# A change to a kernel

A Trainium2 kernel in Tile. Each change is traced through the code before it is run; then its result is given, and at the end why.

## The inputs

From the reference program:

~~~python
kernel_name = 'mk_seq_preln_d1_jaxref_r4_da95c1'
_drawn_inputs = setup_inputs
def setup_inputs(seed: int=0):
    np.random.seed(seed)
    _w = jnp.asarray
    def _L0_attn_setup():
        import jax, jax.numpy as jnp
        import numpy as np
        B, S, D = (4, 512, 256)
        key = jax.random.key(seed)
        k1, k2, k3, k4 = jax.random.split(key, 4)
        x = jax.random.normal(k1, (B, S, D), dtype=jnp.float32)
        Qw = jax.random.normal(k2, (D, D), dtype=jnp.float32) / 40
        Kw = jax.random.normal(k3, (D, D), dtype=jnp.float32) / 40
        Vw = jax.random.normal(k4, (D, D), dtype=jnp.float32) / 40
        return {'x': x, 'Qw': Qw, 'Kw': Kw, 'Vw': Vw}
    _L0_attn_in = _L0_attn_setup()
    def _L0_ffn_setup():
        import jax, jax.numpy as jnp
        import numpy as np
        D_IN, D_H, D_OUT = (256, 256, 256)
        D_MOE = 1024
        N_EXPERTS = 8
        TOP_K = 2
        key = jax.random.key(seed)
        ks = jax.random.split(key, 10)
        s = lambda d: 1.0 / np.sqrt(d)
        x = jax.random.normal(ks[0], (2, 512, D_IN), dtype=jnp.float32)
        W_in = jax.random.normal(ks[1], (D_IN, D_H), dtype=jnp.float32) * s(D_IN)
        b_in = jnp.zeros((D_H,), jnp.float32)
        W_gate = jax.random.normal(ks[2], (D_H, N_EXPERTS), dtype=jnp.float32) * s(D_H)
        b_gate = jnp.zeros((N_EXPERTS,), jnp.float32)
        W1 = jax.random.normal(ks[3], (N_EXPERTS, D_H, D_MOE), dtype=jnp.float32) * s(D_H)
        b1 = jnp.zeros((N_EXPERTS, D_MOE), jnp.float32)
        W2 = jax.random.normal(ks[4], (N_EXPERTS, D_MOE, D_H), dtype=jnp.float32) * s(D_MOE)
        b2 = jnp.zeros((N_EXPERTS, D_H), jnp.float32)
        W_out = jax.random.normal(ks[5], (D_H, D_OUT), dtype=jnp.float32) * s(D_H)
        b_out = jnp.zeros((D_OUT,), jnp.float32)
        return {'x': x, 'W_in': W_in, 'b_in': b_in, 'W_gate': W_gate, 'b_gate': b_gate, 'W1': W1, 'b1': b1, 'W2': W2, 'b2': b2, 'W_out': W_out, 'b_out': b_out}
    _L0_ffn_in = _L0_ffn_setup()
    _d = {'L0_attn_x': _L0_attn_in['x'], 'L0_attn_Qw': _L0_attn_in['Qw'], 'L0_attn_Kw': _L0_attn_in['Kw'], 'L0_attn_Vw': _L0_attn_in['Vw'], 'L0_ffn_W_in': _L0_ffn_in['W_in'], 'L0_ffn_b_in': _L0_ffn_in['b_in'], 'L0_ffn_W_gate': _L0_ffn_in['W_gate'], 'L0_ffn_b_gate': _L0_ffn_in['b_gate'], 'L0_ffn_W1': _L0_ffn_in['W1'], 'L0_ffn_b1': _L0_ffn_in['b1'], 'L0_ffn_W2': _L0_ffn_in['W2'], 'L0_ffn_b2': _L0_ffn_in['b2'], 'L0_ffn_W_out': _L0_ffn_in['W_out'], 'L0_ffn_b_out': _L0_ffn_in['b_out']}
    _x0 = _d['L0_attn_x']
    _d['L0_attn_x'] = jax.random.normal(jax.random.fold_in(jax.random.key(seed), 1), (1, 4096, 256), dtype=_x0.dtype)
    del _x0
    return _d
def setup_inputs(seed=0):
    import zlib
    import numpy as np
    out = dict(_drawn_inputs(seed))
    spreads = {'L0_ffn_b_in': (0.0, 0.1),
     'L0_ffn_b_gate': (0.0, 0.1),
     'L0_ffn_b1': (0.0, 0.1),
     'L0_ffn_b2': (0.0, 0.1),
     'L0_ffn_b_out': (0.0, 0.1)}
    factors = {}
    for name, (base, spread) in spreads.items():
        noise = np.random.default_rng([zlib.crc32(name.encode()), seed]).standard_normal(out[name].shape)
        drawn = base * np.exp(spread * noise) if base else spread * noise
        out[name] = jnp.asarray(drawn.astype(out[name].dtype))
    for name, factor in factors.items():
        out[name] = (out[name] * factor).astype(out[name].dtype)
    return out
~~~

## The kernel

This version passes the check below.

~~~python
from contextlib import ExitStack
import concourse.bass as bass
import concourse.tile as tile
from concourse import mybir
from concourse.bass import ds, ts
from concourse.masks import make_identity, make_upper_triangular
from concourse._compat import with_exitstack
F32 = mybir.dt.float32
I32 = mybir.dt.int32
AF = mybir.ActivationFunctionType
ALU = mybir.AluOpType
AX = mybir.AxisListType
SP = mybir.EngineType.SP
P = 128
EPS = 1e-5
MASKED = -1e38
TB = 512
QB = 256
NS = 24
SB = 256
TOPK = 2
USUAL = 36
@with_exitstack
def preln_attention_moe_kernel(
    ctx: ExitStack,
    tc: tile.TileContext,
    x: bass.AP,
    Qw: bass.AP,
    Kw: bass.AP,
    Vw: bass.AP,
    W_in: bass.AP,
    b_in: bass.AP,
    W_gate: bass.AP,
    b_gate: bass.AP,
    W1: bass.AP,
    b1: bass.AP,
    W2: bass.AP,
    b2: bass.AP,
    W_out: bass.AP,
    b_out: bass.AP,
    out: bass.AP,
):
    nc = tc.nc
    _, S, D = x.shape
    NE, _, FF = W1.shape
    NT = S // P
    NB = S // TB
    TPB = TB // P
    ND = D // P
    NF = FF // P
    QSCALE = 1.0 / D**0.5
    R = S + SB
    NBLK = (TOPK * S - NE) // SB + NE
    NONE = TOPK * S
    SU = SB // P
    xs = x.rearrange("o (b t p) d -> (o b) p t d", t=TPB, p=P)
    outs = out.rearrange("o (n p) d -> (o n) p d", p=P)
    const = ctx.enter_context(tc.tile_pool(name="const", bufs=1))
    stream = ctx.enter_context(tc.tile_pool(name="stream", bufs=1))
    dram = ctx.enter_context(tc.tile_pool(name="dram", bufs=1, space=bass.MemoryType.DRAM))
    psum = ctx.enter_context(tc.tile_pool(name="psum", bufs=1, space=bass.MemoryType.PSUM))
    def ps_mm(name):
        return psum.tile([P, TB], F32, tag="mm", name=name, bufs=4)
    def ps_tr(name):
        return psum.tile([P, TB], F32, tag="tr", name=name, bufs=2)
    def ps_o(name):
        return psum.tile([P, TB], F32, tag="o", name=name, bufs=2)
    rows = dram.tile([S + P, D], F32, name="rows")
    slots = dram.tile([NE * R, 1], I32, name="slots")
    bias1 = dram.tile([NE * P, NF], F32, name="bias1")
    parts = dram.tile([TOPK * S, D], F32, name="parts")
    xb = [stream.tile([P, TPB, D], F32, tag=f"x{b}", name=f"x{b}") for b in range(NB)]
    def load_square(w, name):
        t = const.tile([P, ND, w.shape[1]], F32, tag=name, name=name)
        nc.sync.dma_start(out=t, in_=w.rearrange("(c p) e -> p c e", p=P))
        return t
    def load_row(v, name):
        t = const.tile([P, v.shape[0]], F32, tag=name, name=name)
        nc.sync.dma_start(out=t, in_=v.partition_broadcast(P))
        return t
    kw_sb = load_square(Kw, "kw")
    qw_sb = load_square(Qw, "qw")
    for j in range(TPB):
        nc.sync.dma_start(out=xb[0][:, j, :], in_=xs[0][:, j, :])
    vw_sb = load_square(Vw, "vw")
    for b in range(1, NB):
        nc.sync.dma_start(out=xb[b], in_=xs[b])
    DG = D + NE
    win_sb = const.tile([P, ND, DG], F32, tag="win", name="win")
    nc.sync.dma_start(out=win_sb[:, :, :D], in_=W_in.rearrange("(c p) e -> p c e", p=P))
    wgate_sb = load_square(W_gate, "wgate")
    wout_sb = load_square(W_out, "wout")
    bgate_bc = load_row(b_gate, "bgate")
    bin_bc = load_row(b_in, "bin")
    bout_bc = load_row(b_out, "bout")
    NBR = NE * NF + ND
    brows = const.tile([NBR, P], F32, tag="brows", name="brows")
    nc.sync.dma_start(out=brows[: NE * NF, :], in_=b1.rearrange("e (f p) -> (e f) p", p=P))
    nc.sync.dma_start(out=brows[NE * NF :, :], in_=b_in.rearrange("(c p) -> c p", p=P))
    ident = const.tile([P, P], F32, tag="ident", name="ident")
    make_identity(nc, ident)
    mask = const.tile([P, P], F32, tag="mask", name="mask")
    nc.gpsimd.memset(mask, 0.0)
    nc.gpsimd.affine_select(
        out=mask,
        in_=mask,
        compare_op=ALU.is_ge,
        fill=MASKED,
        base=0,
        pattern=[[1, P]],
        channel_multiplier=-1,
    )
    ones = const.tile([P, P], F32, tag="ones", name="ones")
    nc.gpsimd.memset(ones, 1.0)
    half = const.tile([P, NT], F32, tag="half", name="half")
    nc.gpsimd.memset(half, -0.5)
    def prepare_biases():
        ptb = ps_tr("pbias")
        nc.tensor.transpose(ptb[:, :NBR], brows, ident[:NBR, :NBR])
        biasT = const.tile([P, NBR], F32, tag="biasT", name="biasT")
        nc.vector.tensor_copy(biasT, ptb[:, :NBR])
        nc.sync.dma_start(
            out=bias1.rearrange("(e p) f -> p e f", p=P),
            in_=biasT[:, : NE * NF].rearrange("p (e f) -> p e f", f=NF),
        )
        winT = attn.tile([P, ND, D], F32, tag="s", name="winT", bufs=NS)
        for k in range(ND):
            pt = ps_tr(f"pwin{k}")
            for c in range(ND):
                nc.tensor.transpose(pt[:, ts(c, P)], win_sb[:, c, ts(k, P)], ident)
            nc.vector.tensor_copy(winT[:, k, :], pt[:, :D])
        for c in range(ND):
            pg = ps_o(f"pwg{c}")
            for k in range(ND):
                nc.tensor.matmul(
                    pg[:, :NE],
                    lhsT=winT[:, k, ts(c, P)],
                    rhs=wgate_sb[:, k, :],
                    start=(k == 0),
                    stop=(k == ND - 1),
                )
            nc.vector.tensor_copy(win_sb[:, c, D:], pg[:, :NE])
        binc = attn.tile([P, ND, P], F32, tag="s", name="binc", bufs=NS)
        nc.vector.tensor_copy(
            binc, biasT[:, NE * NF :].unsqueeze(2).to_broadcast([P, ND, P])
        )
        pg = ps_o("pbg")
        for k in range(ND):
            nc.tensor.matmul(
                pg[:, :NE],
                lhsT=binc[:, k, :],
                rhs=wgate_sb[:, k, :],
                start=(k == 0),
                stop=(k == ND - 1),
            )
        nc.vector.tensor_tensor(bgate_bc, pg[:, :NE], bgate_bc, ALU.add)
    stats = ctx.enter_context(tc.tile_pool(name="stats", bufs=4))
    lns = [
        tuple(
            const.tile([P, NT, w], F32, tag=f"ln{k}{s}", name=f"ln{k}{s}")
            for s, w in (("mv", 2), ("rstd", 1), ("shift", 1))
        )
        for k in range(2)
    ]
    def ln_stats(k, t):
        st = stats.tile([P, 6], F32, tag="bn", name=f"bn{k}_{t}")
        nc.vector.bn_stats(out=st, in_=xb[t // TPB][:, t % TPB, :])
        nc.vector.bn_aggr(out=lns[k][0][:, t, :], in_=st)
    def ln_finish(k, s):
        mv, rstd, shift = lns[k]
        nc.gpsimd.tensor_scalar_add(rstd[:, s, 0], mv[:, s, 1], EPS)
        nc.gpsimd.tensor_tensor(rstd[:, s, 0], rstd[:, s, 0], half[:, s], ALU.pow)
        nc.vector.scalar_tensor_tensor(
            shift[:, s, :], mv[:, s, 0:1], -1.0, rstd[:, s, :], ALU.mult, ALU.mult
        )
    def ln_rows(k, b, pool):
        ln_finish(k, ts(b, TPB))
        _, rstd, shift = lns[k]
        zs = []
        for j in range(TPB):
            t = b * TPB + j
            z = pool.tile([P, D], F32, tag=f"z{k}", name=f"z{k}_{t}", bufs=TPB)
            nc.vector.tensor_scalar(
                z, xb[b][:, j, :], rstd[:, t, :], shift[:, t, :], ALU.mult, ALU.add
            )
            zs.append(z)
        return zs
    def turn(k, b, zs, zT):
        for c in range(ND):
            pt = ps_tr(f"pz{k}_{b}_{c}")
            for j in range(TPB):
                nc.tensor.transpose(pt[:, ts(j, P)], zs[j][:, ts(c, P)], ident)
            nc.vector.tensor_copy(zT[:, c, :], pt)
    share = [const.tile([P, NT], F32, tag=f"share{k}", name=f"share{k}") for k in range(TOPK)]
    seen = const.tile([P, NE], F32, tag="seen0", name="seen0")
    nc.gpsimd.memset(seen, 0.0)
    def enter(b, zs, pool):
        zT = pool.tile([P, ND, TB], F32, tag="z1T", name=f"z1T{b}", bufs=1)
        turn(1, b, zs, zT)
        hr = pool.tile([P, TPB, D], F32, tag="hr", name=f"hr{b}", bufs=1)
        lg = pool.tile([P, TPB, NE], F32, tag="lg", name=f"lg{b}", bufs=2)
        for j in range(TPB):
            ph = ps_mm(f"ph{b}_{j}")
            for c in range(ND):
                nc.tensor.matmul(
                    ph[:, :DG],
                    lhsT=zT[:, c, ts(j, P)],
                    rhs=win_sb[:, c, :],
                    start=(c == 0),
                    stop=(c == ND - 1),
                )
            nc.vector.tensor_tensor(lg[:, j, :], ph[:, D:DG], bgate_bc, ALU.add)
            nc.vector.tensor_tensor(hr[:, j, :], ph[:, :D], bin_bc, ALU.add)
        nc.sync.dma_start(
            out=rows[ts(b, TB), :].rearrange("(t p) d -> p t d", p=P), in_=hr
        )
        return lg
    def route(b, lg, seen, pool):
        def small(name, w=1):
            return pool.tile([P, TPB, w], F32, tag=name, name=f"{name}{b}", bufs=2)
        def wide(a):
            return a.to_broadcast([P, TPB, NE])
        top = [small(f"top{k}") for k in range(TOPK)]
        hot = [small(f"hot{k}", NE) for k in range(TOPK)]
        prob, best = small("prob", NE), small("best")
        nc.vector.tensor_reduce(best, lg, AX.X, ALU.max)
        nc.vector.tensor_tensor(lg, lg, wide(best), ALU.subtract)
        nc.scalar.activation(prob, lg, AF.Exp)
        left = prob
        for k in range(TOPK):
            nc.vector.tensor_reduce(top[k], left, AX.X, ALU.max)
            nc.vector.tensor_tensor(hot[k], left, wide(top[k]), ALU.is_equal)
            nc.vector.tensor_tensor(hot[k], hot[k], rank, ALU.mult)
            nc.vector.tensor_reduce(best, hot[k], AX.X, ALU.max)
            nc.vector.tensor_tensor(hot[k], hot[k], wide(best), ALU.is_equal)
            if k == 0:
                left = small("left", NE)
                nc.vector.scalar_tensor_tensor(left, hot[0], -2.0, prob, ALU.mult, ALU.add)
        both = small("both", NE)
        nc.vector.tensor_tensor(both, hot[0], hot[1], ALU.add)
        past = small("past", NE)
        nc.vector.tensor_copy(past[:, 0, :], seen)
        for j in range(1, TPB):
            nc.vector.tensor_tensor(past[:, j, :], past[:, j - 1, :], both[:, j - 1, :], ALU.add)
        now = const.tile([P, NE], F32, tag=f"seen{b + 1}", name=f"seen{b + 1}")
        nc.vector.tensor_tensor(now, past[:, TPB - 1, :], both[:, TPB - 1, :], ALU.add)
        pk = ps_o(f"pk{b}")
        pkv = pk[:, : TPB * NE]
        nc.tensor.matmul(
            pkv, lhsT=before, rhs=both.rearrange("p t e -> p (t e)"), start=True, stop=False
        )
        nc.tensor.matmul(
            pkv, lhsT=ones, rhs=past.rearrange("p t e -> p (t e)"), start=False, stop=True
        )
        place = small("place", NE)
        nc.vector.tensor_tensor(
            place, pkv.rearrange("p (t e) -> p t e", e=NE), first, ALU.add
        )
        for k in range(TOPK):
            nc.vector.tensor_tensor(hot[k], hot[k], place, ALU.mult)
            at, ati = small(f"at{k}"), pool.tile(
                [P, TPB], I32, tag=f"ati{k}", name=f"ati{k}_{b}", bufs=2
            )
            nc.vector.tensor_reduce(at, hot[k], AX.X, ALU.add)
            nc.vector.tensor_copy(ati, at[:, :, 0])
            for j in range(TPB):
                put = nc.gpsimd.indirect_dma_start(
                    out=slots,
                    out_offset=bass.IndirectOffsetOnAxis(ap=ati[:, j : j + 1], axis=0),
                    in_=assign[:, b * TPB + j, k : k + 1],
                    in_offset=None,
                )
                tc.declare_no_dep(put.ins, group="slots", reason="slots are distinct")
                tc.add_to_no_dep_group("slots", put.ins)
        tot = small("tot")
        nc.vector.tensor_tensor(tot, top[0], top[1], ALU.add)
        nc.vector.reciprocal(tot, tot)
        for k in range(TOPK):
            nc.vector.tensor_tensor(
                share[k][:, ts(b, TPB)], top[k][:, :, 0], tot[:, :, 0], ALU.mult
            )
        nc.gpsimd.tensor_tensor(
            xb[b], xb[b], bout_bc.unsqueeze(1).to_broadcast([P, TPB, D]), ALU.add
        )
        return now
    with tc.tile_pool(name="attn", bufs=1) as attn:
        zT = [attn.tile([P, ND, TB], F32, tag=f"zT{b}", name=f"zT{b}") for b in range(NB)]
        vb = [attn.tile([P, TPB, D + 1], F32, tag=f"v{b}", name=f"v{b}") for b in range(NB)]
        qk_sb = attn.tile([P, ND, D], F32, tag="qk", name="qk")
        qT = {}
        def prepare_scores():
            wT = {}
            for name, w in (("qwT", qw_sb), ("kwT", kw_sb)):
                wT[name] = attn.tile([P, ND, D], F32, tag=name, name=name)
                pt = ps_tr(f"p{name}")
                for h in range(ND):
                    for c in range(ND):
                        nc.tensor.transpose(pt[:, ts(h * ND + c, P)], w[:, c, ts(h, P)], ident)
                nc.vector.tensor_copy(wT[name].rearrange("p h d -> p (h d)"), pt)
            for c in range(ND):
                pp = ps_mm(f"pqk{c}")
                for h in range(ND):
                    nc.tensor.matmul(
                        pp[:, :D],
                        lhsT=wT["qwT"][:, h, ts(c, P)],
                        rhs=wT["kwT"][:, h, :],
                        start=(h == 0),
                        stop=(h == ND - 1),
                    )
                nc.vector.tensor_scalar_mul(qk_sb[:, c, :], pp[:, :D], QSCALE)
        def rows0(b):
            for t in range(b * TPB, (b + 1) * TPB):
                ln_stats(0, t)
            return ln_rows(0, b, attn)
        def project(b):
            qT[b] = attn.tile([P, ND, TB], F32, tag="qT", name=f"qT{b}", bufs=2)
            for o in range(ND):
                pp = ps_mm(f"pq{b}_{o}")
                for c in range(ND):
                    nc.tensor.matmul(
                        pp,
                        lhsT=qk_sb[:, c, ts(o, P)],
                        rhs=zT[b][:, c, :],
                        start=(c == 0),
                        stop=(c == ND - 1),
                    )
                nc.vector.tensor_copy(qT[b][:, o, :], pp)
            nc.gpsimd.memset(vb[b][:, :, D : D + 1], 1.0)
            for j in range(TPB):
                pv = ps_o(f"pv{b}_{j}")
                for c in range(ND):
                    nc.tensor.matmul(
                        pv[:, :D],
                        lhsT=zT[b][:, c, ts(j, P)],
                        rhs=vw_sb[:, c, :],
                        start=(c == 0),
                        stop=(c == ND - 1),
                    )
                nc.scalar.copy(vb[b][:, j, :D], pv[:, :D])
        KU = QB // P
        QPB = TB // QB
        def scores(g):
            b, q = divmod(g, QPB)
            ss, mx = [], None
            top = attn.tile([P, QB], F32, tag="top", name=f"top{g}", bufs=2)
            for c in range(g + 1):
                ps = ps_mm(f"ps{g}_{c}")
                s = attn.tile([P, KU, QB], F32, tag="s", name=f"s{g}_{c}", bufs=NS)
                ss.append(s)
                for u in range(KU):
                    kt = c * KU + u
                    lo = u * P if c == g else 0
                    for d in range(ND):
                        nc.tensor.matmul(
                            ps[:, u * QB + lo : (u + 1) * QB],
                            lhsT=zT[kt // TPB][:, d, ts(kt % TPB, P)],
                            rhs=qT[b][:, d, q * QB + lo : (q + 1) * QB],
                            start=(d == 0),
                            stop=(d == ND - 1),
                        )
                flat = s.rearrange("p u q -> p (u q)")
                if c < g:
                    nc.scalar.copy(flat, ps)
                    if c == 0:
                        mx = flat
                    else:
                        old = mx
                        mx = attn.tile([P, TB], F32, tag="mx", name=f"mx{g}_{c}", bufs=2)
                        nc.vector.tensor_tensor(mx, ps, old, ALU.max)
                    continue
                for u in range(KU):
                    on = slice(u * P, (u + 1) * P)
                    nc.vector.tensor_tensor(
                        s[:, u, on], ps[:, u * QB + u * P : u * QB + (u + 1) * P], mask, ALU.add
                    )
                    if u + 1 < KU:
                        nc.scalar.copy(s[:, u, (u + 1) * P :], ps[:, u * QB + (u + 1) * P : (u + 1) * QB])
                if mx is None:
                    nc.vector.tensor_copy(top, s[:, 0, :])
                else:
                    nc.vector.tensor_tensor(top, mx[:, :QB], mx[:, QB:], ALU.max)
                    nc.vector.tensor_tensor(top, top, s[:, 0, :], ALU.max)
                for u in range(1, KU):
                    nc.vector.tensor_tensor(
                        top[:, u * P :], top[:, u * P :], s[:, u, u * P :], ALU.max
                    )
            pt = ps_tr(f"pt{g}")
            for u in range(KU):
                nc.tensor.transpose(pt[:, ts(u, P)], top[:, ts(u, P)], ident)
            m = attn.tile([P, KU], F32, tag="m", name=f"m{g}", bufs=2)
            nc.vector.tensor_reduce(
                m, pt[:, :QB].rearrange("p (u k) -> p u k", k=P), AX.X, ALU.max
            )
            dg = attn.tile([P, KU, P], F32, tag="dg", name=f"dg{g}", bufs=2)
            for u in range(KU):
                nc.vector.tensor_scalar_mul(dg[:, u, :], ident, m[:, u : u + 1])
            pm = ps_tr(f"pmax{g}")
            nc.tensor.matmul(
                pm[:, :QB],
                lhsT=ones,
                rhs=dg.rearrange("p u k -> p (u k)"),
                start=True,
                stop=True,
            )
            for c in range(g + 1):
                s = ss[c]
                if c < g:
                    nc.vector.tensor_tensor(
                        s, s, pm[:, :QB].unsqueeze(1).to_broadcast([P, KU, QB]), ALU.subtract
                    )
                    nc.scalar.activation(s, s, AF.Exp)
                    continue
                for u in range(KU):
                    nc.vector.tensor_tensor(
                        s[:, u, u * P :], s[:, u, u * P :], pm[:, u * P : QB], ALU.subtract
                    )
                    nc.scalar.activation(s[:, u, u * P :], s[:, u, u * P :], AF.Exp)
            return ss
        def attend(g, ss):
            po = [ps_o(f"po{g}_{u}") for u in range(KU)]
            for c in range(g + 1):
                for k in range(KU):
                    kt = c * KU + k
                    for u in range(k if c == g else 0, KU):
                        nc.tensor.matmul(
                            po[u][:, : D + 1],
                            lhsT=ss[c][:, k, ts(u, P)],
                            rhs=vb[kt // TPB][:, kt % TPB, :],
                            start=(kt == 0),
                            stop=(kt == g * KU + u),
                        )
            for u in range(KU):
                t = g * KU + u
                rinv = attn.tile([P, 1], F32, tag="rinv", name=f"rinv{t}", bufs=4)
                nc.vector.reciprocal(rinv, po[u][:, D : D + 1])
                xt = xb[t // TPB][:, t % TPB, :]
                nc.vector.scalar_tensor_tensor(
                    xt, po[u][:, :D], rinv, xt, ALU.mult, ALU.add
                )
                ln_stats(1, t)
        prepare_scores()
        turn(0, 0, rows0(0), zT[0])
        project(0)
        ahead = rows0(1)
        before = const.tile([P, P], F32, tag="before", name="before")
        make_upper_triangular(nc, before, 1.0, diag=False)
        rank = const.tile([P, TPB, NE], F32, tag="rank", name="rank")
        first = const.tile([P, TPB, NE], F32, tag="first", name="first")
        number = const.tile([P, NE], F32, tag="number", name="number")
        for e in range(NE):
            nc.gpsimd.memset(rank[:, :, e : e + 1], float(NE - e))
            nc.gpsimd.memset(first[:, :, e : e + 1], float(e * R))
            nc.gpsimd.memset(number[:, e : e + 1], float(e))
        blocks = const.tile([P, NBLK], F32, tag="blocks", name="blocks")
        nc.gpsimd.iota(
            blocks, [[1, NBLK]], base=0, channel_multiplier=0, allow_small_or_imprecise_dtypes=True
        )
        assign = const.tile([P, NT, TOPK], I32, tag="assign", name="assign")
        nc.gpsimd.iota(assign, [[TOPK * P, NT], [1, TOPK]], base=0, channel_multiplier=TOPK)
        empty = attn.tile([P, NE * R // P], I32, tag="s", name="empty", bufs=NS)
        nc.gpsimd.memset(empty, NONE)
        nc.sync.dma_start(out=slots.rearrange("(p n) o -> p (n o)", p=P), in_=empty)
        zero = attn.tile([P, D], F32, tag="s", name="zero", bufs=NS)
        nc.gpsimd.memset(zero, 0.0)
        nc.sync.dma_start(out=rows[S:, :], in_=zero)
        prepare_biases()
        row = scores(0)
        rows1 = None
        for g in range(NT // KU):
            b, q = divmod(g, QPB)
            nxt = None
            if q == 0 and b + 1 < NB:
                turn(0, b + 1, ahead, zT[b + 1])
            if g + 1 < NT // KU:
                nxt = scores(g + 1)
            if q == 0 and b + 1 < NB:
                project(b + 1)
            lg = None
            if rows1 is not None:
                lg = enter(b - 1, rows1, attn)
                rows1 = None
            if q == QPB - 1 and b + 2 < NB:
                ahead = rows0(b + 2)
            attend(g, row)
            row = nxt
            if lg is not None:
                seen = route(b - 1, lg, seen, attn)
            if q == QPB - 1:
                rows1 = ln_rows(1, b, attn)
        seen = route(NB - 1, enter(NB - 1, rows1, attn), seen, attn)
    pn = ps_o("pn")
    nc.tensor.matmul(pn[:, :NE], lhsT=ones, rhs=seen, start=True, stop=True)
    count = const.tile([P, NE], I32, tag="count", name="count")
    nc.vector.tensor_scalar_add(count, pn[:, :NE], float(SB - 1))
    nc.vector.tensor_single_scalar(count, count, SB.bit_length() - 1, ALU.arith_shift_right)
    need = const.tile([P, NE], F32, tag="need", name="need")
    nc.vector.tensor_copy(need, count)
    upto = const.tile([P, NE], F32, tag="upto", name="upto")
    nc.vector.tensor_tensor_scan(upto, ones[:, :NE], need, 0.0, ALU.mult, ALU.add)
    start = const.tile([P, NE], F32, tag="start", name="start")
    nc.vector.tensor_tensor(start, upto, need, ALU.subtract)
    def table(name, *w, dt=F32):
        return const.tile([P, NBLK, *w], dt, tag=name, name=name)
    def over_blocks(a):
        return a.unsqueeze(1).to_broadcast([P, NBLK, NE])
    grid = table("grid", NE)
    nc.vector.tensor_tensor(
        grid, over_blocks(upto), blocks.unsqueeze(2).to_broadcast([P, NBLK, NE]), ALU.is_le
    )
    whose, base = table("whose", 1), table("base", 1)
    nc.vector.tensor_reduce(whose, grid, AX.X, ALU.add)
    nc.vector.tensor_scalar_min(whose, whose, float(NE - 1))
    nc.vector.tensor_tensor(
        grid, over_blocks(number), whose.to_broadcast([P, NBLK, NE]), ALU.is_equal
    )
    nc.vector.tensor_tensor(grid, grid, over_blocks(start), ALU.mult)
    nc.vector.tensor_reduce(base, grid, AX.X, ALU.add)
    nc.vector.tensor_tensor(base, blocks.unsqueeze(2), base, ALU.subtract)
    nc.vector.tensor_scalar(base, base, float(S // SB), float(SB), ALU.min, ALU.mult)
    nc.vector.scalar_tensor_tensor(base, whose, float(R), base, ALU.mult, ALU.add)
    total = const.tile([P, 1], I32, tag="total", name="total")
    nc.vector.tensor_copy(total, upto[:, NE - 1 :])
    whose_i, base_i = table("whose_i", dt=I32), table("base_i", dt=I32)
    nc.vector.tensor_copy(whose_i, whose[:, :, 0])
    nc.vector.tensor_copy(base_i, base[:, :, 0])
    moe = ctx.enter_context(tc.tile_pool(name="moe", bufs=1))
    sure = "whose and base are clamped when they are computed"
    def fetch(n):
        e = nc.values_load(
            whose_i[:1, n : n + 1],
            engines=[SP],
            min_val=0,
            max_val=NE - 1,
            skip_runtime_bounds_check_because=sure,
        )
        at = nc.values_load(
            base_i[:1, n : n + 1],
            engines=[SP],
            min_val=0,
            max_val=NE * R - SB,
            skip_runtime_bounds_check_because=sure,
        )
        slot = const.tile([P, SU], I32, tag="slot", name=f"slot{n}", bufs=4)
        nc.sync.dma_start(
            out=slot, in_=slots[ds(at, SB), :].rearrange("(p u) o -> p (u o)", u=SU)
        )
        token = const.tile([P, SU], I32, tag="token", name=f"token{n}", bufs=4)
        nc.vector.tensor_single_scalar(token, slot, 1, ALU.arith_shift_right)
        h = moe.tile([P, SU, D], F32, tag="h", name=f"h{n}", bufs=3)
        for u in range(SU):
            nc.gpsimd.indirect_dma_start(
                out=h[:, u, :],
                out_offset=None,
                in_=rows,
                in_offset=bass.IndirectOffsetOnAxis(ap=token[:, u : u + 1], axis=0),
            )
        w1 = moe.tile([P, ND, FF], F32, tag="w1", name=f"w1_{n}", bufs=3)
        nc.sync.dma_start(out=w1, in_=W1[ds(e, 1)].rearrange("o (c p) f -> p (o c) f", p=P))
        w2 = moe.tile([P, NF, D], F32, tag="w2", name=f"w2_{n}", bufs=3)
        nc.sync.dma_start(out=w2, in_=W2[ds(e, 1)].rearrange("o (f p) d -> p (o f) d", p=P))
        c1 = moe.tile([P, NF], F32, tag="c1", name=f"c1_{n}", bufs=3)
        nc.sync.dma_start(out=c1, in_=bias1[ds(e * P, P), :])
        c2 = moe.tile([P, D], F32, tag="c2", name=f"c2_{n}", bufs=3)
        nc.sync.dma_start(out=c2, in_=b2[ds(e, 1), :].to_broadcast([P, D]))
        return slot, h, w1, w2, c1, c2
    def hidden(n, got):
        _, h, w1, _, c1, _ = got
        hT = moe.tile([P, ND, SB], F32, tag="hT", name=f"hT{n}", bufs=2)
        pt = ps_tr(f"pt{n}")
        for c in range(ND):
            for u in range(SU):
                nc.tensor.transpose(pt[:, ts(c * SU + u, P)], h[:, u, ts(c, P)], ident)
        nc.vector.tensor_copy(hT.rearrange("p c s -> p (c s)"), pt)
        mid = moe.tile([P, NF, SB], F32, tag="mid", name=f"mid{n}", bufs=2)
        for f in range(NF):
            pm = ps_mm(f"pm{n}_{f}")
            for c in range(ND):
                nc.tensor.matmul(
                    pm[:, :SB],
                    lhsT=w1[:, c, ts(f, P)],
                    rhs=hT[:, c, :],
                    start=(c == 0),
                    stop=(c == ND - 1),
                )
            nc.scalar.activation(mid[:, f, :], pm[:, :SB], AF.Relu, bias=c1[:, f : f + 1])
        return mid
    def contribute(n, got, mid):
        slot, _, _, w2, _, c2 = got
        pe = ps_o(f"pe{n}")
        for u in range(SU):
            for f in range(NF):
                nc.tensor.matmul(
                    pe[:, ts(u, D)],
                    lhsT=mid[:, f, ts(u, P)],
                    rhs=w2[:, f, :],
                    start=(f == 0),
                    stop=(f == NF - 1),
                )
        for u in range(SU):
            y = moe.tile([P, D], F32, tag="y", name=f"y{n}_{u}", bufs=6)
            nc.vector.tensor_tensor(y, pe[:, ts(u, D)], c2, ALU.add)
            put = nc.gpsimd.indirect_dma_start(
                out=parts,
                out_offset=bass.IndirectOffsetOnAxis(ap=slot[:, u : u + 1], axis=0),
                in_=y,
                in_offset=None,
                bounds_check=NONE - 1,
                oob_is_err=False,
            )
            tc.declare_no_dep(put.ins, group="parts", reason="assignments are distinct")
            tc.add_to_no_dep_group("parts", put.ins)
    def work(lo, hi):
        got = {n: fetch(n) for n in range(lo, min(lo + 2, hi))}
        mid = hidden(lo, got[lo])
        for n in range(lo, hi):
            if n + 2 < hi:
                got[n + 2] = fetch(n + 2)
            following = hidden(n + 1, got[n + 1]) if n + 1 < hi else None
            contribute(n, got.pop(n), mid)
            mid = following
    blocks_needed = nc.values_load(
        total[:1, :1],
        min_val=0,
        max_val=NBLK,
        skip_runtime_bounds_check_because="the sum of the experts' blocks",
    )
    work(0, USUAL)
    with tc.If(blocks_needed > USUAL):
        work(USUAL, NBLK)
    yps = []
    for b in range(NB):
        yp = moe.tile([P, TPB, TOPK, D], F32, tag=f"w{b % 2 + 1}", name=f"yp{b}", bufs=3)
        got = parts[ts(b, TB * TOPK), :].rearrange("(t p k) d -> p t k d", p=P, k=TOPK)
        for j in range(0, TPB, 1 if b == 0 else TPB):
            on = slice(j, j + (1 if b == 0 else TPB))
            nc.sync.dma_start(out=yp[:, on], in_=got[:, on])
        yps.append(yp)
    def gather(b):
        yp = yps[b]
        acc = moe.tile([P, TPB, D], F32, tag="acc", name=f"acc{b}", bufs=2)
        for j in range(TPB):
            t = b * TPB + j
            nc.scalar.mul(acc[:, j, :], yp[:, j, 0, :], share[0][:, t : t + 1])
            nc.vector.scalar_tensor_tensor(
                acc[:, j, :],
                yp[:, j, 1, :],
                share[1][:, t : t + 1],
                acc[:, j, :],
                ALU.mult,
                ALU.add,
            )
        aT = moe.tile([P, ND, TB], F32, tag="aT", name=f"aT{b}", bufs=2)
        pts = [ps_tr(f"pa{b}_{c}") for c in range(ND)]
        for j in range(TPB):
            for c in range(ND):
                nc.tensor.transpose(pts[c][:, ts(j, P)], acc[:, j, ts(c, P)], ident)
        for c in range(ND):
            nc.scalar.copy(aT[:, c, :], pts[c])
        return aT
    def leave(b, aT):
        ot = moe.tile([P, TPB, D], F32, tag="ot", name=f"ot{b}", bufs=3)
        for j in range(TPB):
            pf = ps_mm(f"pf{b}_{j}")
            for c in range(ND):
                nc.tensor.matmul(
                    pf[:, :D],
                    lhsT=aT[:, c, ts(j, P)],
                    rhs=wout_sb[:, c, :],
                    start=(c == 0),
                    stop=(c == ND - 1),
                )
            nc.vector.tensor_tensor(ot[:, j, :], pf[:, :D], xb[b][:, j, :], ALU.add)
            if b == NB - 1:
                nc.sync.dma_start(out=outs[b * TPB + j], in_=ot[:, j, :])
        if b < NB - 1:
            nc.sync.dma_start(
                out=outs[b * TPB : (b + 1) * TPB].rearrange("t p d -> p t d"), in_=ot
            )
    aT = gather(0)
    for b in range(NB):
        following = gather(b + 1) if b + 1 < NB else None
        leave(b, aT)
        aT = following
_INS = [
    "L0_attn_x", "L0_attn_Qw", "L0_attn_Kw", "L0_attn_Vw",
    "L0_ffn_W_in", "L0_ffn_b_in", "L0_ffn_W_gate", "L0_ffn_b_gate",
    "L0_ffn_W1", "L0_ffn_b1", "L0_ffn_W2", "L0_ffn_b2", "L0_ffn_W_out", "L0_ffn_b_out",
]
_OUTS = [((1, 4096, 256), "float32")]
def kernel(**inputs):
    import numpy as _np
    import concourse.bacc as _bacc
    import concourse.tile as _tile
    from concourse import mybir as _mybir
    from concourse.bass_utils import run_bass_kernel_spmd as _run
    nc = _bacc.Bacc("TRN2", target_bir_lowering=False, num_devices=1)
    arrays, args = {}, []
    for name in _INS:
        a = _np.ascontiguousarray(inputs[name])
        arrays[f"in_{name}_dram"] = a
        args.append(nc.dram_tensor(f"in_{name}_dram", a.shape, _mybir.dt.from_np(a.dtype), kind="ExternalInput").ap())
    for i, (shape, dtype) in enumerate(_OUTS):
        dt = _mybir.dt.from_np(_np.dtype(dtype))
        args.append(nc.dram_tensor(f"out_{i}_dram", shape, dt, kind="ExternalOutput").ap())
    with _tile.TileContext(nc) as tc:
        preln_attention_moe_kernel(tc, *args)
    r = _run(nc, [arrays], core_ids=[0])
    got = tuple(r.results[0][f"out_{i}_dram"] for i in range(len(_OUTS)))
    return got[0]
~~~

## The check

Each version is built for the chip and then run in the instruction-level simulator with its race detector on. The run must end, and the outputs must be finite and agree with the reference within bounds. A version can fail by a data race, a semaphore race, a deadlock, NaN or inf, wrong values, a read of memory that it has not written, or a refusal by the build. The simulator fills memory that was never written with NaN and refuses most reads of bytes that still belong to an earlier tile. Tile gives a tile its slot at its first write; tiles of one tag take their slots in the order in which the code first writes them, while other ready work may be reordered; a deadlock over slots is found when the kernel is built. The race detector takes semaphore waits and drains, with what follows from them, as order. Queue order serves between TensorE's matmuls and transposes, except in the row-tile case below; on another engine it does not order a compute instruction's write after an earlier compute instruction's read, whatever the distance. It also counts as data races, when nothing orders them, two engines on one PSUM bank and 32-partition quadrant, reads included; two matmuls from different row tiles of one tiling mode into one bank and quadrant; and two Pool instructions in which different Q7 cores both read or both write the same 16 partitions, the cores being counted from each operand's start partition. A wait on an engine's compute instruction covers its earlier compute instructions. Most reads of SBUF or PSUM bytes last written under another tensor's name are refused, padding included.

## Change 1, to the kernel above

~~~diff
--- before.py
+++ after.py
@@ -166,16 +166,17 @@
         st = stats.tile([P, 6], F32, tag="bn", name=f"bn{k}_{t}")
         nc.vector.bn_stats(out=st, in_=xb[t // TPB][:, t % TPB, :])
         nc.vector.bn_aggr(out=lns[k][0][:, t, :], in_=st)
-    def ln_finish(k, s):
-        mv, rstd, shift = lns[k]
+    def ln_rstd(k, b):
+        s = ts(b, TPB)
+        mv, rstd, _ = lns[k]
         nc.gpsimd.tensor_scalar_add(rstd[:, s, 0], mv[:, s, 1], EPS)
         nc.gpsimd.tensor_tensor(rstd[:, s, 0], rstd[:, s, 0], half[:, s], ALU.pow)
+    def ln_rows(k, b, pool):
+        s = ts(b, TPB)
+        mv, rstd, shift = lns[k]
         nc.vector.scalar_tensor_tensor(
             shift[:, s, :], mv[:, s, 0:1], -1.0, rstd[:, s, :], ALU.mult, ALU.mult
         )
-    def ln_rows(k, b, pool):
-        ln_finish(k, ts(b, TPB))
-        _, rstd, shift = lns[k]
         zs = []
         for j in range(TPB):
             t = b * TPB + j
@@ -308,10 +309,10 @@
                         stop=(h == ND - 1),
                     )
                 nc.vector.tensor_scalar_mul(qk_sb[:, c, :], pp[:, :D], QSCALE)
-        def rows0(b):
+        def stats0(b):
             for t in range(b * TPB, (b + 1) * TPB):
                 ln_stats(0, t)
-            return ln_rows(0, b, attn)
+            ln_rstd(0, b)
         def project(b):
             qT[b] = attn.tile([P, ND, TB], F32, tag="qT", name=f"qT{b}", bufs=2)
             for o in range(ND):
@@ -439,9 +440,10 @@
                 )
                 ln_stats(1, t)
         prepare_scores()
-        turn(0, 0, rows0(0), zT[0])
+        stats0(0)
+        turn(0, 0, ln_rows(0, 0, attn), zT[0])
         project(0)
-        ahead = rows0(1)
+        stats0(1)
         before = const.tile([P, P], F32, tag="before", name="before")
         make_upper_triangular(nc, before, 1.0, diag=False)
         rank = const.tile([P, TPB, NE], F32, tag="rank", name="rank")
@@ -468,24 +470,25 @@
         rows1 = None
         for g in range(NT // KU):
             b, q = divmod(g, QPB)
-            nxt = None
-            if q == 0 and b + 1 < NB:
-                turn(0, b + 1, ahead, zT[b + 1])
-            if g + 1 < NT // KU:
-                nxt = scores(g + 1)
-            if q == 0 and b + 1 < NB:
-                project(b + 1)
+            nxt = scores(g + 1) if g + 1 < NT // KU else None
+            coming = q == 0 and b + 1 < NB
+            if coming:
+                ahead = ln_rows(0, b + 1, attn)
             lg = None
             if rows1 is not None:
                 lg = enter(b - 1, rows1, attn)
                 rows1 = None
-            if q == QPB - 1 and b + 2 < NB:
-                ahead = rows0(b + 2)
+            if coming:
+                turn(0, b + 1, ahead, zT[b + 1])
+                project(b + 1)
             attend(g, row)
             row = nxt
             if lg is not None:
                 seen = route(b - 1, lg, seen, attn)
             if q == QPB - 1:
+                ln_rstd(1, b)
+                if b + 2 < NB:
+                    stats0(b + 2)
                 rows1 = ln_rows(1, b, attn)
         seen = route(NB - 1, enter(NB - 1, rows1, attn), seen, attn)
     pn = ps_o("pn")
~~~

### Trace

Step 1. The hunks, in order.
- `ln_finish` is split. `ln_rstd(k, b)` holds the two Pool ops on `rstd[:, s, 0]`. `ln_rows` now holds the `shift` op and the z writes (tags `z0`, `z1`, 4 slots each).
- `rows0` becomes `stats0`: four `ln_stats` calls, then `ln_rstd(0, b)`, with no z tiles.
- Prologue: `stats0(0)`, then `turn(0, 0, ln_rows(0, 0, attn), zT[0])`, `project(0)` and `stats0(1)`.
- Loop: `scores(g + 1)` comes first, then `ln_rows(0, b + 1)`, `enter(b - 1)`, `turn(0, b + 1)`, `project(b + 1)` and `attend(g)`. At odd q come `ln_rstd(1, b)`, `stats0(b + 2)` and `ln_rows(1, b)`. The order in tags `tr` (2 banks), `mm` (4), `o` (2), `s` (24), `z0` and `qT` is touched.

Step 2. Constants: S=4096, so NT=32, NB=8, TPB=4, KU=2, QPB=2, ND=2, and g runs from 0 to 15. `scores(g)` makes g+1 tiles of tag `s`. Its last use of each is in `attend(g)`.

Step 3. Is `rstd` written before each `ln_rows`? For k=0, block 0 comes from `stats0(0)` and block 1 from `stats0(1)`, both in the prologue. Block b+2 comes from `stats0(b + 2)` at g=2b+1 and is read at g=2b+2: block 2 is written at g=1 and read at g=2, and block 7 is written at g=11 (b=5) and read at g=12. For k=1, `ln_rstd(1, b)` follows `attend(2b+1)`, which runs the last `ln_stats(1, t)` of the block, and `ln_rows(1, b)` follows that. Each name has its writer. The Pool-to-Vector hop on `rstd` gets a semaphore from Tile's dependency tracking. The operands are those of the old `ln_finish`, all SBUF, so Pool never touches PSUM.

Step 4. Does `stats0(b + 2)` read `xb[b + 2]` unmodified? `attend` adds into `xb` only for its own block: at g=1 that is block 0, while `stats0(2)` reads block 2. At g=12, `ln_rows(0, 7)` reads `xb[7]`, which `attend(14)` first changes later in the code. The layer-0 input is intact.

Step 5. Are `zT` and `qT` ready for `scores`? At g=0, `scores(1)` reads `zT[0]` and `qT[0]`, from the prologue. `turn` and `project(1)` follow in the same trip. At g=1, `scores(2)` reads `zT[1]` and `qT[1]`. At g=11, `scores(12)` reads `qT[6]`, written at g=10. At g=13, `scores(14)` would read `qT[7]`, from g=12. `qT` has two slots: `qT[2]`, at g=2, replaces `qT[0]`, last read in `scores(1)`. The dataflow holds.

Step 6. Do the z tiles fit? `z0` block b+1 is written at even g and read by `turn` in the same trip, before block b+2 is written two trips later. `z1` block b is written at the end of odd g and read by `enter` in the next trip. Four slots serve each, so no hold-up starts there.

Step 7. The slots of tag `s`. When `scores(g + 1)` is traced, the g+1 tiles of `scores(g)` are still live, and it wants g+2 more, 2g+3 in all.
- g=0: 3. `empty`, `zero`, `winT` and `binc` borrow this tag only in the prologue, and their readers (the two DMAs and the `prepare_biases` matmuls) do not depend on the loop.
- g=10: 11 + 12 = 23, which fits in 24.
- g=11: 12 + 13 = 25, one over.
- g=12: 13 + 14 = 27, three over.
- g=14: 15 + 16 = 31.

So from g=11 on, some of the later score tiles must wait for `attend(g)` to free tiles, although `attend(g)` stands later in the code. Can `attend(g)` be pulled ahead? It is other ready work, provided its own PSUM tiles `po` in tag `o` can get their first write.

Step 8. What stands before `po` in tag `o`, within the trip? At g=11 (q=1), `coming` is false and `rows1` is None, so no `o` tile lies between `scores(12)` and `attend(11)`. Earlier `o` tiles are `po10_*` and then `pk4` of `route(4)`. `pk4` depends on `enter(4)`, whose `tr` and `mm` tiles come before those of `scores(12)`. `attend(11)` can start, tiles come free, and the 13th tile of `scores(12)` gets its slot. This trip finishes.

Step 9. g=12: b=6, q=0, and `coming` is true since 7 < 8. `scores(13)` comes first. Thirteen tiles `s12_*` are live and 11 slots are free, so `s13_0` to `s13_10` are written. `s13_11` waits for a release of an `s12` tile, which only `attend(12)` brings.

`attend(12)` first writes `po12_0` in tag `o`. Before it in that tag stand `pv7_0` to `pv7_3`, from `project(7)`:
`pv = ps_o(f"pv{b}_{j}")`, with `lhsT=zT[b][:, c, ts(j, P)]`.
They need `zT[7]`, which `turn(0, 7, ...)` writes through `pt = ps_tr(f"pz{k}_{b}_{c}")`, tag `tr`.

What precedes `pz0_7_0` in tag `tr`? Now that `turn` has moved below, `pt13` and `pmax13` of `scores(13)` do, followed by `enter(5)`'s `pz1_5_*`. `pt13` is first written by `nc.tensor.transpose(pt[:, ts(u, P)], top[:, ts(u, P)], ident)`. `top` is computed in the c == g branch from `mx` and from `s` of c=13, so it needs `s13_13`, which lies behind `s13_11` in tag `s`.

The chain closes: `s13_11` → release by `attend(12)` → `po12_0` → `pv7_*` first → `zT[7]` → `pz0_7_*` → `pt13` first → `top13` → `s13_13` → `s13_11`.

Step 10. Can any link be loosened by reordering? Each is a data dependency, the wait for a free slot of the full tag `s`, or the first-write order within one tag (`s`, `o`, `tr`). The free banks in `tr` and `o` do not matter, since the order holds whatever is free. Releases of `s12` tiles can come from nothing but the `attend(12)` matmuls, their last readers. No link gives.

Step 11. Was the same chain open in the kernel above? There `turn(0, 7, ahead, zT[7])` stood ahead of `scores(13)`, so `pz0_7_*` came before `pt13` and `zT[7]` was complete. `pv7_*` then needed only `vw_sb` and `zT[7]` and could run while `scores(13)` waited for slots. `pq7_*` sat behind `ps13_*` in `mm`, but `pv7_*` does not read `qT`. The moved `turn` is therefore what closes the cycle.

Step 12. The remaining places, briefly. At g=14 `coming` is false and `enter(6)` uses only `tr` and `mm`, so `attend(14)` would be free to run. Capacity is unchanged: no tile grew and none was added.

Step 13. Weighing. The dataflow, stats, z slots and `qT` slots all close. The one fault is the slot cycle at g=12, and it exists on every schedule, because it uses only tag order, the wait for a slot of the full tag `s` and true dependencies. Such a cycle over slots is found when the kernel is built, before any value is computed. The forecast is a deadlock at block 7's turn and projection.

Verdict before the run: it deadlocks (chance of passing: 4 in 100).

### Result

The version deadlocked.

~~~text
DeadlockException: Deadlock detected!
Tile s13_11_3062 (needed by I-3067, InstTensorCopy from kernel.py::364) is waiting for a slot of tag 's' of pool 'attn' (bufs=24); all of that tag's slots are held by s12_0_2722, s12_10_2810, s12_11_2819, s12_12_2828, s12_1_2729, s12_2_2738, s12_3_2747, s12_4_2756, s12_5_2765, s12_6_2774, s12_7_2783, s12_8_2792, s12_9_2801, s13_0_2965, s13_10_3053, s13_1_2972, s13_2_2981, s13_3_2990, s13_4_2999, s13_5_3008, s13_6_3017, s13_7_3026, s13_8_3035, s13_9_3044.
If the tiles on a line above must be live at the same time, raise bufs= for their tag or give some of them another tag.
  line 708, in kernel: with _tile.TileContext(nc) as tc:
~~~

## Trying a fix

Step 9 found it: `s13_11` waits among the 24 slots of tag `s`, held by 13 `s12` and 11 `s13` tiles. The repair tried here lets `po12_0` precede block 7's projection; within the trip only `pv7_*` stand before it in tag `o`.

~~~diff
--- before.py
+++ after.py
@@ -329,5 +329,5 @@
             nc.gpsimd.memset(vb[b][:, :, D : D + 1], 1.0)
             for j in range(TPB):
-                pv = ps_o(f"pv{b}_{j}")
+                pv = ps_mm(f"pv{b}_{j}")
                 for c in range(ND):
                     nc.tensor.matmul(
~~~

In tag `mm`, `pv7_*` follow `ps13_*`, `ph5_*` and `pq7_*`, while `po12_0` follows only earlier trips' tiles in `o`; `attend(12)` can free `s12` slots. It needs `vb` blocks 0 to 6, written by g=10, and no `mm` tile. Both helpers allocate one bank, so PSUM stays at eight. The new risk is `pv` holding up scores in `mm`; `vb[7]` comes before `scores(14)`, whose wait `attend(13)` can still end. A hidden race remains a small risk. Chance of passing: 93 in 100.

The patched version passed the check.

The run confirms the simulated patched version, not run on a chip; the prologue's `pv0_*` and the loop's were tested only together. The patch cures the fault for the check and keeps the change's order of calls. The `pv` tiles give up their place in `o` and now share four `mm` banks with scores, `enter` and `pq`. Raising `NS` to 27 would meet g=12's demand, but three more slots of 2,048 bytes a partition would not fit in SBUF beside the other tiles.

## Why change 1 failed

The rule that decides the case is given by the check: tiles of one tag are first written in code order, whatever banks are free. The message shows only the tag `s` end of the cycle; the links through `o` and `tr` follow from the code. Before the change, the place of `turn(0, b + 1, ahead, zT[b + 1])` ahead of `scores(g + 1)` protected these lines, although as many score tiles were wanted.

On a chip. The build stops while the instructions are being ordered, so no program exists and nothing reaches a chip.

The trace in hindsight. Step 9 decided it: it names the waiting tile and follows the chain through tags `o` and `tr`. The message confirms the slot arithmetic of steps 7 and 9 and agrees with step 10, that no reordering frees a slot. Step 11 correctly names what protected the earlier kernel. Steps 8 and 12, on g=11 and g=14, agree with the pass of the patched version, which still wants more than 24 slots there. Step 1 overstates one detail: of the tags it lists, only `tr` and `mm` change their first-write order. In `o`, `s`, `z0` and `qT` the order is the same before and after the change, while that of tag `bn`, which it leaves out, does change. No later step rests on this. No step rested on left-out lines, and the run showed no second fault.

To carry over. When a change moves a block that writes tiles of shared tags, in SBUF or PSUM, past the stage whose tiles overflow a shared tag, find every trip that wants more slots than exist; here g=11 is the first and can finish, and g=12 cannot. Check in each that the stage which frees them does not stand, in any other tag, behind a tile that needs the blocked stage to finish.
